# A change to a kernel

A Trainium2 kernel in raw Bass. Each change is traced through the code before it is run; then its result is given, and at the end why.

## The inputs

From the reference program:

~~~python
kernel_name = 'mk_seq_preln_d1_jaxref_r2_c3e78d'
~~~

The reference program's inputs, by name, type and shape:

~~~text
L0_attn_x: float32 [2, 8192, 512]
L0_attn_Wq: float32 [512, 512]
L0_attn_bq: float32 [512]
L0_attn_Wk: float32 [512, 512]
L0_attn_bk: float32 [512]
L0_attn_Wv: float32 [512, 512]
L0_attn_bv: float32 [512]
L0_attn_Wg1: float32 [512, 16]
L0_attn_bg1: float32 [16]
L0_attn_Wg2: float32 [16, 512]
L0_attn_bg2: float32 [512]
L0_ffn_router_w: float32 [64, 512]
L0_ffn_w_gate: float32 [64, 512, 384]
L0_ffn_w_up: float32 [64, 512, 384]
L0_ffn_w_down: float32 [64, 384, 512]
L0_ffn_ws_gate_up: float32 [512, 768]
L0_ffn_ws_down: float32 [384, 512]
~~~

## The kernel

This version passes the check below. Parts that the changes do not touch are left out, as marked.

~~~python
import math
from contextlib import ExitStack
import concourse.bass as bass
from concourse import mybir
ACT = mybir.ActivationFunctionType
ALU = mybir.AluOpType
AX = mybir.AxisListType
f32, f32r, bf16, i32 = mybir.dt.float32, mybir.dt.float32r, mybir.dt.bfloat16, mybir.dt.int32
P = 128
DIM = 512
KC = DIM // P
H, D = 16, 32
C = 64
# ... lines 14 to 17 left out
NTOK = BATCH * LEN
TB = 256
NT = TB // P
NCH = TB // C
NBLK = NTOK // TB
E, TOPK, CAP = 64, 8, 256
F = 384
FC = F // P
SLOTS = E * CAP
ST = CAP // P
# ... lines 28 to 30 left out
NEG = -3.0e38
NOWHERE = 32768
# ... lines 33 to 38 stand in the diff
           "X2Ta": 3, "X2Tb": 0, "RL": 1, "GU0": 2, "RLT": 3, "GU1": 0, "GU2": 1, "KTok0": 2, "KTok1": 0, "DK": 3,
           "DN0": 1, "DN1": 2}
JOBS = list(BANK_OF)
PROJECT = ["G1", "Qa", "G2a", "Qb", "G2b", "Ka", "Kb", "V0", "V1", "KTok0", "KTok1", "DK"]
class Event:
    def __init__(self, sem, n, early):
        self.sem, self.n, self.early = sem, n, early
    def after(self, block, k):
        return self.early + self.n * block + k + 1
class Turn:
    def __init__(self, pair, odd):
        self.pair, self.odd = pair, odd
    def value(self, event, k=None, back=0):
        k = event.n - 1 if k is None else k
        return self.pair * (2 * event.n) + event.after(self.odd - back, k)
    def next(self, n=1):
        return Turn(self.pair, self.odd + n)
    @property
    def buf(self):
        return self.odd % 2
def layer_kernel(nc, x, Wq, bq, Wk, bk, Wv, bv, Wg1, bg1, Wg2, bg2, router_w, w_gate, w_up, w_down,
                 ws_gate_up, ws_down, out):
    x_rows = x.rearrange("b l d -> (b l) d").rearrange("(n t p) d -> n p t d", t=NT, p=P)
    out_flat = out.rearrange("b l d -> (b l) d")
# ... lines 63 to 77 stand in the diff
            return ctx.enter_context(nc.sbuf_tensor(name, shape, dt))
        def sem(name):
            return ctx.enter_context(nc.semaphore(name))
        ident = sb("ident", [P, P])
# ... lines 82 to 90 stand in the diff
        wsgu = [sb(f"wsgu{i}", [P, KC, 2 * F], f32r) for i in "hl"]
        wsd = [sb(f"wsd{i}", [P, FC, DIM], f32r) for i in "hl"]
# ... lines 93 to 98 left out
        bvb = sb("bvb", [P, DIM])
        b1 = sb("b1", [GP, 1])
# ... lines 101 to 107 stand in the diff
        ve1 = sb("ve1", [P, NT])
        rs1 = sb("rs1", [P, NT])
        sh1 = sb("sh1", [P, NT])
        XN = sb("XN", [P, NT, DIM])
        XT = [sb(f"XT{i}", [P, KC, TB], f32r) for i in "hl"]
        z1 = sb("z1", [GP, TB])
        t1 = sb("t1", [GP, TB])
        s1 = sb("s1", [GP, TB])
        AL = sb("AL", [P, KC, TB])
        EX = sb("EX", [P, KC, TB])
# ... lines 118 to 124 left out
        S = sb("S", [P, KC, D])
        U = sb("U", [P, KC, D])
        R = sb("R", [P, NCH, KC, D])
        MX = [sb(f"MX{i}", [P, 8]) for i in range(2)]
        PR = [sb(f"PR{i}", [P, 8, C]) for i in range(2)]
# ... lines 130 to 143 left out
        PB = sb("PB", [P, NT, E])
        rsu = sb("rsu", [P, NT])
        rre = sb("rre", [P, NT])
        top = sb("top", [P, NT, 8])
# ... lines 148 to 162 stand in the diff
        bank = [ctx.enter_context(nc.psum_tensor(f"bank{i}", [P, 512], f32)) for i in range(GB)]
        sa = ctx.enter_context(nc.psum_tensor("sa", [P, 2, 512], f32))
        pt_bank = ctx.enter_context(nc.psum_tensor("pt_bank", [P, 512], f32))
        ot_bank = ctx.enter_context(nc.psum_tensor("ot_bank", [P, 512], f32))
        begun = sem("begun")
        consts_made = sem("consts_made")
# ... lines 169 to 175 stand in the diff
        w_low = sem("w_low")
        pool_chain = sem("pool_chain")
        pe_apart, dve_apart, pool_apart = (sem(f"{e}_apart") for e in ("pe", "dve", "pool"))
        primed = []
        def event(name, n=1):
            primed.append(Event(sem(name), n, n))
            return primed[-1]
# ... lines 183 to 190 stand in the diff
        xn_ready = event("xn_ready")
# ... lines 192 to 241 left out
        m_ready = event("m_ready")
# ... lines 243 to 249 stand in the diff
        hh_ready = event("hh_ready", 3)
# ... lines 251 to 254 left out
        READ = {"DK": (dk_used, 0), "G1": (g1_tanh, 1),
# ... lines 256 to 259 left out
                "RLT": (logits_shifted, 0), "GU0": (gu_ready, 0),
# ... lines 261 to 267 stand in the diff
            return [w[:, 0:chunks, i:i + TB] for i in range(0, width, TB)]
        stages = [QT[0], QT[1], KT[0], KT[1], QD, KD, V, X2, KTok, AL, EX]
        staged = []
        for w, src, chunks, width in ((wq, Wq, KC, DIM), (wk, Wk, KC, DIM), (wv, Wv, KC, DIM),
                                      (wsgu, ws_gate_up, KC, 2 * F), (wsd, ws_down, FC, DIM)):
# ... lines 273 to 284 left out
        def _(sp):
            def load_x(t):
                sp.dma_start(X[t.buf][:, :, :], x_rows[t.pair * 2 + t.odd, :, :, :]).then_inc(x_loaded.sem, 16)
            sp.wait_ge(begun, 1)
            load_x(Turn(0, 0))
            for (dst, _, _, src), come in zip(staged[:-1], piece_in):
                sp.dma_start(dst, src).then_inc(come, 16)
            sp.wait_ge(gate_clear, 1)
            sp.dma_start(wg1_f[:, :, 0:GH], Wg1.rearrange("(c p) n -> p c n", p=P)).then_inc(weights_in, 16)
            sp.dma_start(wg2[0:GH, :], Wg2).then_inc(weights_in, 16)
            sp.dma_start(rw, router_w).then_inc(weights_in, 16)
            for dst, src in ((bq4, bq), (bk4, bk), (b2, bg2)):
                sp.dma_start(dst[:, :], src.rearrange("(c p) -> p c", p=P)).then_inc(weights_in, 16)
# ... lines 298 to 305 stand in the diff
                    sp.dma_start(X[t.buf][:, :, :], x_rows[0, :, :, :]).then_inc(x_loaded.sem, 16)
                else:
                    load_x(Turn(t.pair, t.odd + 2))
                sp.wait_ge(rows_ready.sem, t.value(rows_ready))
# ... lines 310 to 315 stand in the diff
            end = NBLK // 2 - 1
            for odd in range(2):
                turn(Turn(end, odd), True)
# ... lines 319 to 324 stand in the diff
            def link(ins):
                links[0] += 1
                ins.then_inc(pool_chain, 1)
                pool.wait_ge(pool_chain, links[0])
            for ev in primed:
                pool.sem_inc(ev.sem, ev.early)
            pool.sem_inc(begun, 1)
# ... lines 332 to 338 stand in the diff
            link(nc.gpsimd.memset(causal[:, :], 0.0))
            for h in range(2):
                link(nc.gpsimd.affine_select(out=causal[h * C:(h + 1) * C, :], in_=causal[h * C:(h + 1) * C, :],
                                             compare_op=ALU.is_ge, fill=NEG, base=0, pattern=[[-1, C]],
                                             channel_multiplier=1))
            link(nc.gpsimd.memset(decay_mask[:, :], math.sqrt(D)))
            for h in range(2):
# ... lines 346 to 359 stand in the diff
            link(nc.gpsimd.memset(keep[:, 0:NBLK:NBLK // BATCH], 0.0))
            nc.gpsimd.memset(neg_half[:, :], -0.5).then_inc(consts_made, 1)
            pool.wait_ge(consts_made, 1)
# ... lines 363 to 371 left out
            def decayed_q(t):
# ... lines 373 to 376 left out
                nc.gpsimd.tensor_tensor(QD[:, :, :], QT[t.buf][:, :, :], EX[:, :, :], ALU.mult).then_inc(qd_half.sem, 1)
# ... lines 378 to 381 left out
                nc.gpsimd.tensor_tensor(first, first, bc(r, HC), ALU.mult).then_inc(qd_ready.sem, 1)
            def decayed_k(t):
# ... lines 384 to 387 left out
                apart(pool, pool_apart)
                nc.gpsimd.tensor_tensor(KD[:, :, :], KT[t.buf][:, :, :], AL[:, :, :], ALU.mult).then_inc(kd_half.sem, 1)
                pool.wait_ge(kd_half.sem, t.value(kd_half))
                apart(pool, pool_apart)
# ... lines 392 to 413 stand in the diff
                    for k in range(NT):
                        rstd2(t, k)
# ... lines 416 to 422 stand in the diff
                act.wait_ge(shift1_ready.sem, t.value(shift1_ready))
                act.wait_ge(xt_filled.sem, t.value(xt_filled, back=1))
                for k in range(NT):
                    ins = nc.scalar.activation(XN[:, k, :], X[t.buf][:, k, :], ACT.Identity, bias=sh1[:, k:k + 1],
                                               scale=rs1[:, k:k + 1])
                ins.then_inc(xn_ready.sem, 1)
# ... lines 429 to 434 left out
            def gate1(t):
                act.wait_ge(g1_filled.sem, t.value(g1_filled))
                act.wait_ge(s1_ready.sem, t.value(s1_ready, back=1))
                nc.scalar.activation(t1[:, :], bank_of("G1")[0:GP, 0:TB], ACT.Tanh, bias=b1h[:, :], scale=0.5).then_inc(g1_tanh.sem, 1)
                nc.scalar.activation(z1[:, :], bank_of("G1")[0:GP, 0:TB], ACT.Identity, bias=b1[:, :], scale=1.0).then_inc(g1_tanh.sem, 1)
# ... lines 440 to 459 left out
            def exp(t, u):
                b = u % 2
                act.wait_ge(max_ready.sem, t.value(max_ready, u))
                for j in range(8):
                    ins = nc.scalar.activation(PR[b][:, j, :], PR[b][:, j, :], ACT.Exp, bias=MX[b][:, j:j + 1], scale=1.0,
# ... lines 465 to 565 left out
        def _(pe):
            seen = []
            def take(job, t, jobs):
                at = jobs.index(job)
# ... lines 570 to 655 left out
            def scores(t, u):
                tile, half = divmod(u, 2)
                q, k, qd, kd = QT[t.buf], KT[t.buf], QD, KD
                def inter(rs):
                    for gl in range(2):
                        for cc in range(2):
                            at = (2 * tile + cc) * C
# ... lines 663 to 671 left out
                def intra():
                    for gl in range(2):
                        for cc in range(2):
                            at = (2 * tile + cc) * C
# ... lines 676 to 756 left out
            def turn_logits(t):
                b = take("RLT", t, JOBS)
                pe.wait_ge(lt_ready.sem, t.value(lt_ready))
                apart(pe, pe_apart)
                for tile in range(NT):
# ... lines 762 to 776 stand in the diff
                    for c in range(KC):
                        last = split_product(b[:, a * TB:(a + 1) * TB],
                                             both(wsgu, ALL, c, slice(a * F + m * P, a * F + (m + 1) * P)),
# ... lines 780 to 789 left out
            pe.wait_ge(consts_made, 1)
# ... lines 791 to 817 left out
            with pe.Fori(0, NBLK // 2) as pair:
                for odd in range(2):
# ... lines 820 to 866 left out
                    down(t, 1, (1, 2))
# ... lines 868 to 874 stand in the diff
                links[0] += 1
                t = links[1]
                dve.wait_ge(dve_chain, links[0] if t is None else t.pair * (2 * LINKS) + (START + t.odd * LINKS + links[0]))
            v = nc.vector
            def bc(ap, n):
                return ap.unsqueeze(2).to_broadcast([ap.shape[0], ap.shape[1], n])
            def mid(ap, n):
                return ap.unsqueeze(1).to_broadcast([ap.shape[0], n, ap.shape[1]])
            def segs(ap):
                return ap.rearrange("p c (s t) -> p (c s) t", t=HC)
            def norm1(t):
                dve.wait_ge(x_loaded.sem, t.value(x_loaded))
                for k in range(NT):
                    ins = v.bn_stats(st1[:, k, :], X[t.buf][:, k, :])
                link(ins)
                apart(dve, dve_apart)
                for k in range(NT):
                    ins = v.bn_aggr(mv1[:, k, :], st1[:, k, :])
                link(ins)
                v.tensor_scalar(ve1[:, :], mv1[:, :, 1], EPS, None, ALU.add).then_inc(var1_ready.sem, 1)
# ... lines 895 to 902 left out
            def decays(t):
# ... lines 904 to 907 left out
                for m in range(KC):
                    ins = v.tensor_tensor_scan(EX[:, m, :], EX[:, m, :], seg_start[:, :], 0.0, ALU.mult, ALU.add)
# ... lines 910 to 915 left out
            def inverse(t, m):
                ins = v.reciprocal(AL[:, m, :], AL[:, m, :])
# ... lines 918 to 927 left out
            def state(t, chunks):
                dve.wait_ge(dk_filled.sem, t.value(dk_filled))
                dve.wait_ge(ot_filled.sem, t.value(ot_filled, back=1))
                for c in chunks:
                    mid_f, end_f = FS[t.buf][:, :, c, 0], FS[t.buf][:, :, c, 1]
                    if c == 0:
                        ins = v.scalar_tensor_tensor(R[:, c, :, :], S[:, :, :], keep[:, bass.ds(t.pair * 2 + t.odd, 1)],
                                                     bc(mid_f, D), ALU.mult, ALU.mult)
                    else:
                        ins = v.tensor_tensor(R[:, c, :, :], S[:, :, :], bc(mid_f, D), ALU.mult)
# ... lines 938 to 940 left out
                    ins = v.tensor_tensor(U[:, :, :], R[:, c, :, :], dk, ALU.add)
# ... lines 942 to 998 left out
            def route_b(t):
# ... lines 1000 to 1004 left out
                for k in range(NT):
                    ins = v.max(top[:, k, :], PB[:, k, :])
                link(ins)
                apart(dve, dve_apart)
                for k in range(NT):
                    ins = v.match_replace(RP[:, k, :], top[:, k, :], PB[:, k, :], -1.0)
                link(ins)
                dve.wait_ge(pos_filled.sem, t.value(pos_filled, back=1))
                v.tensor_tensor(M[:, :, :], RP[:, :, :], PB[:, :, :], ALU.is_lt).then_inc(m_ready.sem, 1)
                dve.wait_ge(m_ready.sem, t.value(m_ready))
                link(v.tensor_tensor(PW[:, :, :], PB[:, :, :], M[:, :, :], ALU.mult))
                link(v.tensor_reduce(rsu[:, :], PW[:, :, :], AX.X, ALU.add))
                link(v.reciprocal(rre[:, :], rsu[:, :]))
# ... lines 1018 to 1041 stand in the diff
                v.tensor_tensor(XT[1][:, half, :], source.rearrange("p (a b) -> p a b", a=2),
                                XT[0][:, half, :].bitcast(f32), ALU.subtract).then_inc(ready.sem, 1)
# ... lines 1044 to 1049 left out
            def hidden(t, m):
# ... lines 1051 to 1054 left out
                v.scalar_tensor_tensor(WG[:, :], WG[:, :], 0.5, b[:, TB:2 * TB], ALU.mult, ALU.mult).then_inc(gu_ready.sem, 1)
            def hidden_low(t, m):
# ... lines 1057 to 1060 left out
                v.tensor_tensor(HT[1][:, m, :], WG[:, :], HT[0][:, m, :].bitcast(f32), ALU.subtract).then_inc(hl_ready.sem, 1)
            def total(t, k):
# ... lines 1063 to 1069 stand in the diff
            for i, (piece, high, low, _) in enumerate(staged):
                if i < len(piece_in):
                    dve.wait_ge(piece_in[i], 16)
                dve.wait_ge(w_high, i + 1)
                v.tensor_tensor(low, piece, high.bitcast(f32), ALU.subtract).then_inc(w_low, 1)
            dve.wait_ge(weights_in, 16 * WEIGHT_DMAS)
            dve.wait_ge(rw_ready, 1)
            v.tensor_tensor(rwT[1][:, :, :], bank[0][:, 0:KC * E].rearrange("p (a b) -> p a b", a=KC),
                            rwT[0][:, :, :].bitcast(f32), ALU.subtract).then_inc(w_low, 1)
# ... lines 1079 to 1094 left out
            with dve.Fori(0, NBLK // 2) as pair:
                for odd in range(2):
# ... lines 1097 to 1137 left out
                    xt_low(t.next(2))
                    route_b(t)
                    total(t, 0)
# ... lines 1141 to 1147 stand in the diff
            return ctx.enter_context(nc.sbuf_tensor(name, shape, dt))
# ... lines 1149 to 1155 stand in the diff
        XG = [sb(f"XG{i}", [P, ST, ROW + 1]) for i in range(2)]
        XH = [sb(f"XH{i}", [P, KC, CAP], f32r) for i in range(2)]
        XL = [sb(f"XL{i}", [P, KC, CAP], f32r) for i in range(2)]
        row_at = [sb(f"row_at{i}", [P, ST], i32) for i in range(2)]
        sum_at = sb("sum_at", [P, ST], i32)
# ... lines 1161 to 1166 left out
        HL = sb("HL", [P, FC, CAP], f32r)
# ... lines 1168 to 1170 left out
        def event(name, n=1):
# ... lines 1172 to 1182 stand in the diff
        gathered = [sem(f"rows_gathered{i}") for i in range(2)]
        sums_in = Event(sem("sums_gathered"), 16 * ST, 0)
        sums_out = Event(sem("sums_scattered"), 16 * ST, 0)
# ... lines 1186 to 1197 left out
        block = ctx.enter_context(nc.Block())
# ... lines 1199 to 1205 stand in the diff
                        sp.wait_ge(wl_ready.sem, split.value(wl_ready, (1, 3, 6)[i]))
                    sp.dma_start(WS[t.buf][:, i * WPART:(i + 1) * WPART].rearrange("p (c n) -> p c n", c=chunks),
                                 src.rearrange("e (c p) n -> e p c n", p=P)[e, :, :, :]).then_inc(w_in[t.buf], 16)
            for odd in range(2):
                load(Turn(0, odd), odd)
# ... lines 1211 to 1216 left out
            sp.wait_ge(w_in[0], 48 * (E // 2 + 1))
            sp.wait_ge(w_in[1], 48 * (E // 2))
        @block.gpsimd
        def _(pool):
            for ev in primed:
                pool.sem_inc(ev.sem, ev.early)
            pool.sem_inc(begun, 1)
            nc.gpsimd.memset(ident[:, :], 0.0).then_inc(ident_made, 1)
# ... lines 1225 to 1234 stand in the diff
                    nc.gpsimd.indirect_dma_start(
                        out=XG[t.buf][:, k, 0:ROW], out_offset=None, in_=norm_dram,
# ... lines 1237 to 1243 stand in the diff
                    nc.gpsimd.indirect_dma_start(
                        out=OG[:, k, :], out_offset=None, in_=out_flat,
                        in_offset=bass.IndirectOffsetOnAxis(ap=sum_at[:, k:k + 1], axis=0), bounds_check=NTOK - 1,
                        oob_is_err=False).then_inc(sums_in.sem, 16)
            def store_sums(t):
                for k in range(ST):
                    pool.wait_ge(sum_ready.sem, t.value(sum_ready, k))
                    apart(pool, pool_apart)
                    nc.gpsimd.indirect_dma_start(
                        out=out_flat, out_offset=bass.IndirectOffsetOnAxis(ap=sum_at[:, k:k + 1], axis=0),
                        in_=OG[:, k, :], in_offset=None, bounds_check=NTOK - 1,
# ... lines 1255 to 1263 stand in the diff
                    pool.wait_ge(xe_filled.sem, t.value(xe_filled))
# ... lines 1265 to 1275 stand in the diff
                for k in range(ST):
                    act.wait_ge(xe_filled.sem, t.value(xe_filled, k))
                    nc.scalar.activation(XH[t.buf][:, :, k * P:(k + 1) * P], bank[TURN[k]][:, :].rearrange("p (c s) -> p c s", c=KC),
                                         ACT.Copy).then_inc(xh_ready.sem, 1)
            def split_high(t, i):
                if i == 0:
                    act.wait_ge(w_in[t.buf], t.pair * 48 + 48 * (t.odd // 2 + 1))
                cols = PIECES[i]
                nc.scalar.activation(WH[t.buf][:, cols], WS[t.buf][:, cols], ACT.Copy).then_inc(wh_ready.sem, 1)
# ... lines 1285 to 1307 left out
        def _(pe):
# ... lines 1309 to 1317 left out
            with pe.Fori(0, E // 2) as pair:
                for odd in range(2):
# ... lines 1320 to 1322 left out
                    for m in range(FC):
                        pe.wait_ge(hf_ready.sem, t.value(hf_ready, m, back=1))
                        for a in range(2):
                            for c in range(KC):
                                at = a * WPART + c * F + m * P
# ... lines 1328 to 1334 left out
                    for m, k in ((0, 0), (1, 0), (0, 1), (1, 1), (2, 0), (2, 1)):
# ... lines 1336 to 1339 left out
                        at = 2 * WPART + m * DIM
                        high, low = HH[:, m, k * P:(k + 1) * P], HL[:, m, k * P:(k + 1) * P]
                        for i, (h, w) in enumerate(((high, WH), (high, WL), (low, WH))):
                            last = nc.tensor.matmul(bank[DOWN[k]][:, :], h, w[odd][:, at:at + DIM],
# ... lines 1344 to 1346 left out
        @block.vector
# ... lines 1348 to 1354 stand in the diff
            def take_weights(t):
                dve.wait_ge(gathered[t.buf], t.pair * (16 * ST) + 16 * ST * (t.odd // 2 + 1))
                v.tensor_copy(WC[t.buf][:, :], XG[t.buf][:, :, bass.ds(t.pair * 2 + (DIM + t.odd), 1)]
                              .rearrange("p k o -> p (k o)")).then_inc(wc_ready.sem, 1)
                dve.wait_ge(wc_ready.sem, t.value(wc_ready))
            def split_low(t, i):
                dve.wait_ge(wh_ready.sem, t.value(wh_ready, i))
                cols = PIECES[i]
                v.tensor_tensor(WL[t.buf][:, cols], WS[t.buf][:, cols], WH[t.buf][:, cols].bitcast(f32),
                                ALU.subtract).then_inc(wl_ready.sem, 1)
            def xl(t):
                for k in range(ST):
                    dve.wait_ge(xh_ready.sem, t.value(xh_ready, k))
                    part = slice(k * P, (k + 1) * P)
                    v.tensor_tensor(XL[t.buf][:, :, part], bank[TURN[k]][:, :].rearrange("p (c s) -> p c s", c=KC),
                                    XH[t.buf][:, :, part].bitcast(f32), ALU.subtract).then_inc(xl_ready.sem, 1)
            def hidden_low(t, m):
                dve.wait_ge(hh_ready.sem, t.value(hh_ready, m))
# ... lines 1373 to 1382 stand in the diff
                    for m in range(FC):
                        dve.wait_ge(gu_tanh.sem, t.value(gu_tanh, m))
                        b = bank[HID[m]]
                        v.scalar_tensor_tensor(WG[:, :], TG[:, :], 1.0, b[:, 0:CAP], ALU.add, ALU.mult).then_inc(wg_ready, 1)
                        dve.wait_ge(wg_ready, pair * 6 + (3 * odd + m + 1))
                        dve.wait_ge(hl_ready.sem, t.value(hl_ready, m, back=1))
                        v.scalar_tensor_tensor(HF[:, m, :], WG[:, :], 0.5, b[:, CAP:2 * CAP], ALU.mult,
                                               ALU.mult).then_inc(hf_ready.sem, 1)
                        dve.wait_ge(hf_ready.sem, t.value(hf_ready, m))
                        if m < 2:
                            split_low(t.next(), 2 * m)
                        hidden_low(t, m)
                        if m < 2:
                            split_low(t.next(), 2 * m + 1)
                    xl(t.next())
# ... lines 1398 to 1403 stand in the diff
                        v.scalar_tensor_tensor(OG[:, k, :], bank[DOWN[k]][:, :], WC[odd][:, k:k + 1], OG[:, k, :], ALU.mult,
                                               ALU.add).then_inc(sum_ready.sem, 1)
# ... lines 1406 to 1423 left out
~~~

## The check

Each version is built for the chip and then run in the instruction-level simulator with its race detector on. The run must end, and the outputs must be finite and agree with the reference within bounds. A version can fail by a data race, a semaphore race, a deadlock, NaN or inf, wrong values, a read of memory that it has not written, or a refusal by the build. The simulator fills memory that was never written with NaN and refuses most reads of bytes that still belong to an earlier tile. The race detector takes semaphore waits and drains, with what follows from them, as order. Queue order serves between TensorE's matmuls and transposes, except in the row-tile case below; on another engine it does not order a compute instruction's write after an earlier compute instruction's read, whatever the distance. It also counts as data races, when nothing orders them, two engines on one PSUM bank and 32-partition quadrant, reads included; two matmuls from different row tiles of one tiling mode into one bank and quadrant; and two Pool instructions in which different Q7 cores both read or both write the same 16 partitions, the cores being counted from each operand's start partition. A wait on an engine's compute instruction covers its earlier compute instructions. Most reads of SBUF or PSUM bytes last written under another tensor's name are refused, padding included.

## Change 1, to the kernel above

~~~diff
--- before.py
+++ after.py
@@ -33,6 +33,8 @@
 GB = 4
 WPART = KC * F
 WCOLS = 3 * WPART
+AHEAD = 3
+EARLY = (slice(0, AHEAD + 1), slice(AHEAD + 1, E))
 PIECES = ([slice(i * WPART // 2, (i + 1) * WPART // 2) for i in range(4)]
           + [slice(2 * WPART + i * DIM, 2 * WPART + (i + 1) * DIM) for i in range(FC)])
 BANK_OF = {"G1": 0, "Qa": 1, "G2a": 2, "Qb": 3, "G2b": 0, "Ka": 1, "Kb": 2, "ATr0": 3, "V0": 0, "V1": 1, "ATr1": 2,
@@ -63,15 +65,16 @@
     out_rows = out_flat.rearrange("(n t p) d -> n p t d", t=NT, p=P)
     norm_dram = nc.dram_tensor("norm_rows", (NTOK, ROW), f32, kind="Internal").ap()
     norm_rows = norm_dram.rearrange("(n t p) d -> n p t d", t=NT, p=P)
-    table_dram = nc.dram_tensor("slot_tokens", (SLOTS, 1), i32, kind="Internal").ap()
+    counts_dram = nc.dram_tensor("token_counts", (E * NBLK, TB), bf16, kind="Internal").ap()
+    ends_dram = nc.dram_tensor("block_ends", (E, NBLK), f32, kind="Internal").ap()
     with nc.allow_non_contiguous_dma(reason="small weights and per-row pieces"):
         phase_tokens(nc, x_rows, Wq, bq, Wk, bk, Wv, bv, Wg1, bg1, Wg2, bg2, router_w,
-                     ws_gate_up, ws_down, out_rows, norm_rows, table_dram)
-        phase_experts(nc, w_gate, w_up, w_down, out_flat, norm_dram, table_dram)
+                     ws_gate_up, ws_down, out_rows, norm_rows, counts_dram, ends_dram)
+        phase_experts(nc, w_gate, w_up, w_down, out_flat, norm_dram, counts_dram, ends_dram)
 def apart(engine, done):
     engine.sem_inc(done, 1)
 def phase_tokens(nc, x_rows, Wq, bq, Wk, bk, Wv, bv, Wg1, bg1, Wg2, bg2, router_w, ws_gate_up,
-                 ws_down, out_rows, norm_rows, table_dram):
+                 ws_down, out_rows, norm_rows, counts_dram, ends_dram):
     ctx = ExitStack()
     with ctx:
         def sb(name, shape, dt=f32):
@@ -82,9 +85,7 @@
         causal = sb("causal", [P, C])
         decay_mask = sb("decay_mask", [P, P])
         seg_start = sb("seg_start", [P, TB])
-        before = sb("before", [P, P], bf16)
-        ones_b = sb("ones_b", [P, P], bf16)
-        slot_base = sb("slot_base", [P, E])
+        upto = sb("upto", [P, TB], bf16)
         neg_half = sb("neg_half", [P, NT])
         keep = sb("keep", [P, NBLK + 1])
         wq, wk, wv = ([sb(f"{n}{i}", [P, KC, DIM], f32r) for i in "hl"] for n in ("wq", "wk", "wv"))
@@ -101,7 +102,6 @@
         b1h = sb("b1h", [GP, 1])
         b2 = sb("b2", [P, KC])
         b2h = sb("b2h", [P, KC])
-        nowhere = sb("nowhere", [P, SLOTS // P], i32)
         X = [sb(f"X{i}", [P, NT, DIM]) for i in range(2)]
         st1 = sb("st1", [P, NT, 6])
         mv1 = sb("mv1", [P, NT, 2])
@@ -148,15 +148,8 @@
         RP = sb("RP", [P, NT, E])
         M = sb("M", [P, NT, E], bf16)
         PW = sb("PW", [P, NT, E])
-        PO = sb("PO", [P, NT, E])
-        VA = sb("VA", [P, NT, E])
-        T1 = sb("T1", [P, NT, E])
-        T2 = sb("T2", [P, NT, E])
-        carry = sb("carry", [P, E])
-        key8 = sb("key8", [P, NT, 8])
-        slot8 = sb("slot8", [P, NT, 8], i32)
-        tokf = sb("tokf", [P, NT])
-        toki = sb("toki", [P, NT], i32)
+        CT = [sb(f"CT{i}", [E, TB], bf16) for i in range(2)]
+        ends = sb("ends", [E, NBLK + 1])
         TG = sb("TG", [P, TB])
         WG = sb("WG", [P, TB])
         HT = [sb(f"HT{i}", [P, FC, TB], f32r) for i in "hl"]
@@ -169,7 +162,7 @@
         consts_done = sem("consts_done")
         gate_clear = sem("gate_clear")
         weights_in = sem("weights_in")
-        table_clear = sem("table_clear")
+        ends_stored = sem("ends_stored")
         rw_turned = sem("rw_turned")
         rw_ready = sem("rw_ready")
         w_high = sem("w_high")
@@ -183,8 +176,7 @@
         x_loaded = event("x_loaded", 16)
         rows_stored = event("rows_stored", 16)
         out_stored = event("out_stored", 16)
-        scattered = Event(sem("scattered"), 16 * TOPK * NT, 0)
-        slots_used = event("slots_used")
+        counts_stored = event("counts_stored", 16)
         var1_ready = event("var1_ready")
         rstd1_ready = event("rstd1_ready")
         shift1_ready = event("shift1_ready")
@@ -243,7 +235,7 @@
         rows_ready = event("rows_ready")
         pos_filled = event("pos_filled")
         pos_used = event("pos_used")
-        slots_ready = event("slots_ready")
+        counts_ready = event("counts_ready")
         gu_filled = event("gu_filled", 3)
         gu_tanh = event("gu_tanh", 3)
         gu_ready = event("gu_ready", 3)
@@ -261,7 +253,7 @@
                 "GU1": (gu_ready, 1), "GU2": (gu_ready, 2), "DN0": (out_ready, 0), "DN1": (out_ready, 1)}
         XT_BANK = (sa[:, 0, :], pt_bank[:, :])
         S_COLS, A_COLS = slice(0, 4 * C), slice(4 * C, 8 * C)
-        POS_COLS = slice(2 * P, 2 * P + 3 * E)
+        COUNTS = ot_bank[0:E, 2 * P:2 * P + TB]
         def bank_of(job):
             return bank[BANK_OF[job]]
         def pieces_of(w, chunks, width):
@@ -298,8 +290,7 @@
             sp.dma_start(b1[0:GH, :], bg1.rearrange("(p o) -> p o", o=1)).then_inc(weights_in, 16)
             sp.dma_start(bvb[:, :], bv.rearrange("(o n) -> o n", o=1).to_broadcast([P, DIM])).then_inc(weights_in, 16)
             load_x(Turn(0, 1))
-            sp.wait_ge(consts_made, 1)
-            sp.dma_start(table_dram.rearrange("(p c) o -> p (c o)", p=P), nowhere[:, :]).then_inc(table_clear, 16)
+            block_counts = counts_dram.rearrange("(e n) t -> n e t", n=NBLK)
             def turn(t, last):
                 sp.wait_ge(x2_ready.sem, t.value(x2_ready))
                 if last:
@@ -310,6 +301,8 @@
                 sp.dma_start(norm_rows[t.pair * 2 + t.odd, :, :, :], XR[:, :, :]).then_inc(rows_stored.sem, 16)
                 sp.wait_ge(out_ready.sem, t.value(out_ready))
                 sp.dma_start(out_rows[t.pair * 2 + t.odd, :, :, :], X2[:, :, :]).then_inc(out_stored.sem, 16)
+                sp.wait_ge(counts_ready.sem, t.value(counts_ready))
+                sp.dma_start(block_counts[t.pair * 2 + t.odd, :, :], CT[t.buf][:, :]).then_inc(counts_stored.sem, 16)
             with sp.Fori(0, NBLK // 2 - 1) as pair:
                 for odd in range(2):
                     turn(Turn(pair, odd), False)
@@ -319,6 +312,10 @@
             sp.wait_ge(x_loaded.sem, 16 * (NBLK + 3))
             sp.wait_ge(rows_stored.sem, 16 * (NBLK + 1))
             sp.wait_ge(out_stored.sem, 16 * (NBLK + 1))
+            sp.wait_ge(counts_stored.sem, 16 * (NBLK + 1))
+            sp.wait_ge(pos_used.sem, NBLK + 1)
+            sp.dma_start(ends_dram, ends[:, 1:NBLK + 1]).then_inc(ends_stored, 16)
+            sp.wait_ge(ends_stored, 16)
         @block.gpsimd
         def _(pool):
             links = [0]
@@ -332,7 +329,6 @@
             nc.gpsimd.memset(wg1_f, 0.0)
             nc.gpsimd.memset(wg2[:, :], 0.0)
             nc.gpsimd.memset(b1[:, :], 0.0).then_inc(gate_clear, 1)
-            link(nc.gpsimd.memset(nowhere[:, :], NOWHERE))
             link(nc.gpsimd.memset(ident[:, :], 0.0))
             link(nc.gpsimd.affine_select(out=ident[:, :], in_=ident[:, :], compare_op=ALU.not_equal, fill=1.0,
                                          base=0, pattern=[[-1, P]], channel_multiplier=1))
@@ -346,14 +342,9 @@
                 link(nc.gpsimd.affine_select(out=decay_mask[h * C:(h + 1) * C, :],
                                              in_=decay_mask[h * C:(h + 1) * C, :], compare_op=ALU.is_gt,
                                              fill=0.0, base=0, pattern=[[0, 2], [1, C]], channel_multiplier=-1))
-            link(nc.gpsimd.memset(before[:, :], 1.0))
-            link(nc.gpsimd.affine_select(out=before[:, :], in_=before[:, :], compare_op=ALU.is_gt, fill=0.0,
+            link(nc.gpsimd.memset(upto[:, :], 1.0))
+            link(nc.gpsimd.affine_select(out=upto[:, 0:P], in_=upto[:, 0:P], compare_op=ALU.is_ge, fill=0.0,
                                          base=0, pattern=[[1, P]], channel_multiplier=-1))
-            link(nc.gpsimd.memset(ones_b[:, :], 1.0))
-            link(nc.gpsimd.iota(slot_base[:, :], pattern=[[2, E]], base=0, channel_multiplier=0,
-                                allow_small_or_imprecise_dtypes=True))
-            link(nc.gpsimd.iota(tokf[:, :], pattern=[[P, NT]], base=0, channel_multiplier=1,
-                                allow_small_or_imprecise_dtypes=True))
             link(nc.gpsimd.memset(seg_start[:, :], 0.0))
             link(nc.gpsimd.memset(seg_start[:, :].rearrange("p (s t) -> p s t", t=HC)[:, :, 0:1], 1.0))
             link(nc.gpsimd.memset(keep[:, :], 1.0))
@@ -392,22 +383,10 @@
                 first = KD[:, :, :].rearrange("p c (n s) -> p (c n) s", s=C)[:, :, 0:HC]
                 m = FS[t.buf][:, :, :, 0].rearrange("p c n -> p (c n)")
                 nc.gpsimd.tensor_tensor(first, first, bc(m, HC), ALU.mult).then_inc(kd_ready.sem, 1)
-            def scatter(t):
-                pool.wait_ge(slots_ready.sem, t.value(slots_ready))
-                apart(pool, pool_apart)
-                for tile in range(NT):
-                    for k in range(TOPK):
-                        nc.gpsimd.indirect_dma_start(
-                            out=table_dram, out_offset=bass.IndirectOffsetOnAxis(ap=slot8[:, tile, k:k + 1], axis=0),
-                            in_=toki[:, tile:tile + 1], in_offset=None, bounds_check=SLOTS - 1,
-                            oob_is_err=False).then_inc(scattered.sem, 16)
-                pool.wait_ge(scattered.sem, t.value(scattered))
-                pool.sem_inc(slots_used.sem, 1)
             rstd1(Turn(0, 0))
             decayed_q(Turn(0, 0))
             decayed_k(Turn(0, 0))
             rstd1(Turn(0, 1))
-            pool.wait_ge(table_clear, 16)
             with pool.Fori(0, NBLK // 2) as pair:
                 for odd in range(2):
                     t = Turn(pair, odd)
@@ -416,7 +395,6 @@
                     rstd1(t.next(2))
                     decayed_k(t.next())
                     decayed_q(t.next())
-                    scatter(t)
         @block.scalar
         def _(act):
             def normalise(t):
@@ -762,15 +740,11 @@
                     last = nc.tensor.transpose(b[:, tile * E:(tile + 1) * E], LT[:, tile * P:(tile + 1) * P], ident[0:E, 0:E])
                 last.then_inc(rlt_filled.sem, 1)
             def positions(t):
-                b = ot_bank[:, POS_COLS]
                 pe.wait_ge(m_ready.sem, t.value(m_ready))
                 pe.wait_ge(pos_used.sem, t.value(pos_used, back=1))
                 pe.wait_ge(ot_evac.sem, t.value(ot_evac))
-                nc.tensor.matmul(b[:, 0:E], before[:, :], M[:, 0, :], start=True, stop=True)
-                nc.tensor.matmul(b[:, E:2 * E], ones_b[:, :], M[:, 0, :], start=True, stop=False)
-                nc.tensor.matmul(b[:, E:2 * E], before[:, :], M[:, 1, :], start=False, stop=True)
-                nc.tensor.matmul(b[:, 2 * E:3 * E], ones_b[:, :], M[:, 0, :], start=True, stop=False)
-                nc.tensor.matmul(b[:, 2 * E:3 * E], ones_b[:, :], M[:, 1, :], start=False, stop=True).then_inc(pos_filled.sem, 1)
+                nc.tensor.matmul(COUNTS[:, :], M[:, 0, :], upto[:, :], start=True, stop=False)
+                nc.tensor.matmul(COUNTS[:, P:TB], M[:, 1, :], upto[:, 0:P], start=False, stop=True).then_inc(pos_filled.sem, 1)
             def gate_up(t, m):
                 b = take(f"GU{m}", t, JOBS)
                 for a in range(2):
@@ -868,7 +842,7 @@
                     positions(t)
         @block.vector
         def _(dve):
-            LINKS = 47
+            LINKS = 39
             links = [0, None]
             def link(ins):
                 ins.then_inc(dve_chain, 1)
@@ -1018,24 +992,13 @@
                 v.tensor_tensor(XR[:, :, DIM:ROW], PW[:, :, :], bc(rre[:, :], E), ALU.mult).then_inc(rows_ready.sem, 1)
             def route_c(t):
                 dve.wait_ge(pos_filled.sem, t.value(pos_filled))
-                b = ot_bank[:, POS_COLS]
-                link(v.tensor_tensor(PO[:, :, :], b[:, 0:NT * E].rearrange("p (a b) -> p a b", a=NT), mid(carry[:, :], NT), ALU.add))
-                v.tensor_tensor(carry[:, :], carry[:, :], b[:, NT * E:(NT + 1) * E], ALU.add).then_inc(pos_used.sem, 1)
-                v.scalar_tensor_tensor(VA[:, :, :], PO[:, :, :], float(CAP), M[:, :, :], ALU.is_lt, ALU.mult)
-                link(v.tensor_scalar(T1[:, :, :], PO[:, :, :], float(P), float(P * P - 1), ALU.is_ge, ALU.mult))
-                link(v.scalar_tensor_tensor(T2[:, :, :], PO[:, :, :], float(P), T1[:, :, :], ALU.mult, ALU.subtract))
-                link(v.tensor_tensor(T1[:, :, :], T2[:, :, :], mid(slot_base[:, :], NT), ALU.add))
-                link(v.tensor_scalar(T2[:, :, :], T1[:, :, :], -1.0, float(NOWHERE), ALU.mult, ALU.add))
-                link(v.tensor_tensor(T1[:, :, :], T2[:, :, :], VA[:, :, :], ALU.mult))
+                dve.wait_ge(pos_used.sem, t.value(pos_used, back=1))
+                dve.wait_ge(counts_stored.sem, t.value(counts_stored, back=2))
                 apart(dve, dve_apart)
-                for k in range(NT):
-                    ins = v.max(key8[:, k, :], T1[:, k, :])
-                link(ins)
-                dve.wait_ge(slots_used.sem, t.value(slots_used, back=1))
-                v.tensor_copy(toki[:, :], tokf[:, :])
-                v.tensor_scalar(slot8[:, :, :], key8[:, :, :], -1.0, float(NOWHERE), ALU.mult, ALU.add).then_inc(slots_ready.sem, 1)
-                dve.wait_ge(slots_ready.sem, t.value(slots_ready))
-                link(v.tensor_scalar(tokf[:, :], tokf[:, :], float(TB), None, ALU.add))
+                before = ends[:, bass.ds(t.pair * 2 + t.odd, 1)]
+                v.tensor_scalar(CT[t.buf][:, :], COUNTS, before, float(CAP), ALU.add, ALU.min).then_inc(counts_ready.sem, 1)
+                v.tensor_tensor(ends[:, bass.ds(t.pair * 2 + (t.odd + 1), 1)], COUNTS[:, TB - 1:TB], before,
+                                ALU.add).then_inc(pos_used.sem, 1)
             def low_part(filled, ready, t, k, source):
                 dve.wait_ge(filled.sem, t.value(filled, k))
                 half = slice(2 * k, 2 * k + 2)
@@ -1063,7 +1026,7 @@
                 dve.wait_ge(dn_filled.sem, t.value(dn_filled, k))
                 v.tensor_tensor(X2[:, k, :], bank_of(f"DN{k}")[:, :], X2[:, k, :], ALU.add).then_inc(out_ready.sem, 1)
             v.memset(sa[:, :, :], 0.0)
-            v.memset(carry[:, :], 0.0)
+            v.memset(ends[:, :], 0.0)
             v.memset(S[:, :, :], 0.0).then_inc(consts_done, 1)
             dve.wait_ge(consts_done, 1)
             dve.wait_ge(consts_made, 1)
@@ -1141,7 +1104,7 @@
                     total(t, 1)
                     route_c(t)
                     assert links[0] == LINKS, links[0]
-def phase_experts(nc, w_gate, w_up, w_down, out_flat, norm_dram, table_dram):
+def phase_experts(nc, w_gate, w_up, w_down, out_flat, norm_dram, counts_dram, ends_dram):
     ctx = ExitStack()
     with ctx:
         def sb(name, shape, dt=f32):
@@ -1149,7 +1112,18 @@
         def sem(name):
             return ctx.enter_context(nc.semaphore(name))
         ident = sb("ident2", [P, P])
-        tokens = sb("tokens", [P, ST * (E + 2)], i32)
+        tokens = sb("tokens", [P, E + AHEAD, ST], i32)
+        ENDS = sb("ENDS", [P, E, NBLK])
+        PAST = sb("PAST", [P, E, NBLK], bf16)
+        slot_no = sb("slot_no", [P, ST])
+        first_row = sb("first_row", [P, E + AHEAD])
+        blocks = sb("blocks", [P, E + AHEAD, ST])
+        count_rows = sb("count_rows", [P, E + AHEAD, ST], i32)
+        first_token = sb("first_token", [P, E + AHEAD, ST])
+        count_at = [sb(f"count_at{i}", [P, ST], i32) for i in range(2)]
+        CR = [sb(f"CR{i}", [P, ST, TB], bf16) for i in range(2)]
+        BELOW = sb("BELOW", [P, ST, TB], bf16)
+        in_block = sb("in_block", [P, ST])
         WS = [sb(f"WS{i}", [P, WCOLS]) for i in range(2)]
         WH = [sb(f"WH{i}", [P, WCOLS], f32r) for i in range(2)]
         WL = [sb(f"WL{i}", [P, WCOLS], f32r) for i in range(2)]
@@ -1172,11 +1146,19 @@
             primed.append(Event(sem(name), n, n))
             return primed[-1]
         ident_made = sem("ident_made")
-        table_in = sem("table_in")
-        pool_apart = sem("pool_apart2")
+        ends_in = [sem(f"ends_in{i}") for i in range(2)]
+        slots_numbered = sem("slots_numbered")
+        rows_known = sem("rows_known")
+        list_chain = sem("list_chain")
+        pool_apart, dve_apart = sem("pool_apart2"), sem("dve_apart2")
         cleared = sem("cleared")
         begun = sem("begun2")
         w_in = [sem(f"expert_weights_in{i}") for i in range(2)]
+        count_at_ready = event("count_at_ready")
+        counts_in = [sem(f"counts_gathered{i}") for i in range(2)]
+        below_ready = event("below_ready")
+        in_block_ready = event("in_block_ready")
+        listed = event("listed")
         row_at_ready = event("row_at_ready")
         sum_at_ready = event("sum_at_ready")
         wc_ready = event("wc_ready")
@@ -1199,7 +1181,10 @@
         @block.sync
         def _(sp):
             sp.wait_ge(begun, 1)
-            sp.dma_start(tokens[:, 0:ST * E], table_dram.rearrange("(p c) o -> p (c o)", p=P)).then_inc(table_in, 16)
+            for i, experts in enumerate(EARLY):
+                row = ends_dram[experts, :].rearrange("e n -> (e n)").rearrange("(o n) -> o n", o=1)
+                sp.dma_start(ENDS[:, experts, :].rearrange("p e n -> p (e n)"),
+                             row.to_broadcast([P, row.shape[1]])).then_inc(ends_in[i], 16)
             def load(t, e, split=None):
                 for i, (src, chunks) in enumerate(((w_gate, KC), (w_up, KC), (w_down, FC))):
                     if split:
@@ -1225,10 +1210,25 @@
             pool.wait_ge(ident_made, 1)
             nc.gpsimd.affine_select(out=ident[:, :], in_=ident[:, :], compare_op=ALU.not_equal, fill=1.0,
                                     base=0, pattern=[[-1, P]], channel_multiplier=1).then_inc(ident_made, 1)
-            pool.wait_ge(table_in, 16)
+            nc.gpsimd.iota(slot_no[:, :], pattern=[[P, ST]], base=0, channel_multiplier=1,
+                           allow_small_or_imprecise_dtypes=True).then_inc(slots_numbered, 1)
+            nc.gpsimd.iota(first_row[:, :], pattern=[[NBLK, E + AHEAD]], base=0, channel_multiplier=0,
+                           allow_small_or_imprecise_dtypes=True).then_inc(slots_numbered, 1)
             pool.wait_ge(cleared, 1)
+            def gather_counts(t):
+                nc.gpsimd.tensor_copy(count_at[t.buf][:, :], count_rows[:, bass.ds(t.pair * 2 + t.odd, 1), :]
+                                      .rearrange("p o k -> p (o k)")).then_inc(count_at_ready.sem, 1)
+                pool.wait_ge(count_at_ready.sem, t.value(count_at_ready))
+                apart(pool, pool_apart)
+                for k in range(ST):
+                    nc.gpsimd.indirect_dma_start(
+                        out=CR[t.buf][:, k, :], out_offset=None, in_=counts_dram,
+                        in_offset=bass.IndirectOffsetOnAxis(ap=count_at[t.buf][:, k:k + 1], axis=0),
+                        bounds_check=E * NBLK - 1, oob_is_err=False).then_inc(counts_in[t.buf], 16)
             def gather_rows(t):
-                nc.gpsimd.tensor_copy(row_at[t.buf][:, :], tokens[:, bass.ds(t.pair * (2 * ST) + t.odd * ST, ST)]).then_inc(row_at_ready.sem, 1)
+                pool.wait_ge(listed.sem, t.value(listed))
+                nc.gpsimd.tensor_copy(row_at[t.buf][:, :], tokens[:, bass.ds(t.pair * 2 + t.odd, 1), :]
+                                      .rearrange("p o k -> p (o k)")).then_inc(row_at_ready.sem, 1)
                 pool.wait_ge(row_at_ready.sem, t.value(row_at_ready))
                 apart(pool, pool_apart)
                 for k in range(ST):
@@ -1237,7 +1237,8 @@
                         in_offset=bass.IndirectOffsetOnAxis(ap=row_at[t.buf][:, k:k + 1], axis=0), bounds_check=NTOK - 1,
                         oob_is_err=False).then_inc(gathered[t.buf], 16)
             def gather_sums(t):
-                nc.gpsimd.tensor_copy(sum_at[:, :], tokens[:, bass.ds(t.pair * (2 * ST) + t.odd * ST, ST)]).then_inc(sum_at_ready.sem, 1)
+                nc.gpsimd.tensor_copy(sum_at[:, :], tokens[:, bass.ds(t.pair * 2 + t.odd, 1), :]
+                                      .rearrange("p o k -> p (o k)")).then_inc(sum_at_ready.sem, 1)
                 pool.wait_ge(sum_at_ready.sem, t.value(sum_at_ready))
                 apart(pool, pool_apart)
                 for k in range(ST):
@@ -1255,9 +1256,14 @@
                         oob_is_err=False).then_inc(sums_out.sem, 16)
                 pool.wait_ge(sums_out.sem, t.value(sums_out))
                 apart(pool, pool_apart)
+            pool.wait_ge(rows_known, 1)
+            gather_counts(Turn(0, 0))
+            gather_counts(Turn(0, 1))
             gather_rows(Turn(0, 0))
+            gather_counts(Turn(0, 2))
             gather_sums(Turn(0, 0))
             gather_rows(Turn(0, 1))
+            pool.wait_ge(rows_known, 2)
             with pool.Fori(0, E // 2) as pair:
                 for odd in range(2):
                     t = Turn(pair, odd)
@@ -1265,11 +1271,14 @@
                     pool.wait_ge(wc_ready.sem, t.value(wc_ready))
                     pool.wait_ge(gathered[t.buf], t.pair * (16 * ST) + 16 * ST)
                     gather_rows(Turn(pair, odd + 2))
+                    gather_counts(Turn(pair, odd + AHEAD))
                     store_sums(t)
                     gather_sums(t.next())
             pool.wait_ge(gathered[0], 16 * ST * (E // 2 + 1))
             pool.wait_ge(gathered[1], 16 * ST * (E // 2 + 1))
             pool.wait_ge(sums_in.sem, 16 * ST * (E + 1))
+            pool.wait_ge(counts_in[0], 16 * ST * (E // 2 + 2))
+            pool.wait_ge(counts_in[1], 16 * ST * (E // 2 + 1))
         @block.scalar
         def _(act):
             def xh(t):
@@ -1348,7 +1357,36 @@
         def _(dve):
             v = nc.vector
             wg_ready = sem("wg_ready")
-            v.memset(tokens[:, ST * E:], NOWHERE)
+            def link(ins, so_far):
+                ins.then_inc(list_chain, 1)
+                dve.wait_ge(list_chain, so_far)
+            def find_blocks(i, so_far):
+                experts, n = EARLY[i], EARLY[i].stop - EARLY[i].start
+                dve.wait_ge(ends_in[i], 16)
+                dve.wait_ge(slots_numbered, 2)
+                apart(dve, dve_apart)
+                for k in range(ST):
+                    link(v.tensor_scalar(PAST[:, experts, :], ENDS[:, experts, :], slot_no[:, k:k + 1], None, ALU.is_le),
+                         so_far + 2 * k + 1)
+                    link(v.tensor_reduce(blocks[:, experts, k], PAST[:, experts, :], AX.X, ALU.add), so_far + 2 * k + 2)
+                v.tensor_scalar(first_token[:, experts, :], blocks[:, experts, :], float(TB), None, ALU.mult)
+                v.tensor_tensor(count_rows[:, experts, :], blocks[:, experts, :],
+                                first_row[:, experts].unsqueeze(2).to_broadcast([P, n, ST]), ALU.add).then_inc(rows_known, 1)
+            def list_tokens(t):
+                dve.wait_ge(counts_in[t.buf], t.pair * (16 * ST) + 16 * ST * (t.odd // 2 + 1))
+                for k in range(ST):
+                    ins = v.tensor_scalar(BELOW[:, k, :], CR[t.buf][:, k, :], slot_no[:, k:k + 1], None, ALU.is_le)
+                ins.then_inc(below_ready.sem, 1)
+                dve.wait_ge(below_ready.sem, t.value(below_ready))
+                v.tensor_reduce(in_block[:, :], BELOW[:, :, :], AX.X, ALU.add).then_inc(in_block_ready.sem, 1)
+                dve.wait_ge(in_block_ready.sem, t.value(in_block_ready))
+                at = bass.ds(t.pair * 2 + t.odd, 1)
+                v.tensor_tensor(tokens[:, at, :].rearrange("p o k -> p (o k)"), in_block[:, :],
+                                first_token[:, at, :].rearrange("p o k -> p (o k)"), ALU.add).then_inc(listed.sem, 1)
+            for i in range(2):
+                v.memset(CR[i][:, :, :], 0.0)
+            v.memset(count_rows[:, E:, :], NOWHERE)
+            v.memset(first_token[:, E:, :], float(NOWHERE))
             v.memset(OG[:, :, :], 0.0)
             v.memset(XG[1][:, :, :], 0.0)
             v.memset(XG[0][:, :, :], 0.0).then_inc(cleared, 1)
@@ -1373,10 +1411,15 @@
                 if m == 0:
                     dve.wait_ge(dn_filled.sem, t.value(dn_filled, back=1))
                 v.tensor_tensor(HL[:, m, :], HF[:, m, :], HH[:, m, :].bitcast(f32), ALU.subtract).then_inc(hl_ready.sem, 1)
+            find_blocks(0, 0)
+            for e in range(2):
+                list_tokens(Turn(0, e))
             for i in range(len(PIECES)):
                 split_low(Turn(0, 0), i)
+            list_tokens(Turn(0, 2))
             xl(Turn(0, 0))
             take_weights(Turn(0, 0))
+            find_blocks(1, 2 * ST)
             with dve.Fori(0, E // 2) as pair:
                 for odd in range(2):
                     t = Turn(pair, odd)
@@ -1398,6 +1441,7 @@
                     for i in range(4, len(PIECES)):
                         split_low(t.next(), i)
                     take_weights(t.next())
+                    list_tokens(t.next(AHEAD))
                     dve.wait_ge(sums_in.sem, t.value(sums_in))
                     for k in range(ST):
                         dve.wait_ge(dn_filled.sem, t.value(dn_filled, k))
~~~

### Trace

1. The hunks in order.
   - Constants: adds `AHEAD = 3` and `EARLY` = experts 0..3 and 4..63.
   - DRAM: `table_dram` goes; `counts_dram` (E*NBLK, TB) bf16 and `ends_dram` (E, NBLK) come.
   - Token SBUF: drops `before`, `ones_b`, `slot_base`, `nowhere`, `carry`, the slot tiles and `tokf`/`toki`; adds `upto`, `CT[2]`, `ends`.
   - Token semaphores: drops `table_clear`, `scattered`, `slots_used`, `slots_ready`; adds `ends_stored`, `counts_stored`, `counts_ready`. `COUNTS` is ot_bank partitions 0..63, columns 256..511.
   - SP stores `CT`, then `ends`. Pool loses the scatter and makes `upto`. PE makes two matmuls in `positions`. DVE rewrites `route_c`; `LINKS` goes from 47 to 39.
   - Expert phase: new tables, `find_blocks`, `list_tokens`, `gather_counts`, their semaphores, and a new `tokens` layout [P, 67, 2].

2. Matmul values. `upto[:, 0:P]` keeps 1 where column - partition >= 0, and columns 128..255 stay 1. The first matmul gives inclusive counts of tile 0 in columns 0..127 and its total in 128..255. The second adds tile 1's inclusive counts on columns 128..255 with `start=False`. The Trainium skill's PSUM page says the first matmul sets the bits of the columns it writes, so the second adds. The output is 256 fp32, 1 KiB, ending exactly at column 512. `COUNTS[:, TB-1:TB]` is the block total.

3. Does the start clear live OT partials? `pe.wait_ge(ot_evac.sem, t.value(ot_evac))` precedes it, so OT has been evacuated. The OT matmul lines are left out. `pos_used` back=1 guards the previous COUNTS reads: its increment rides on the second DVE reader, and a wait on it covers the first.

4. `route_c` arithmetic. `CT = min(COUNTS + before, 256)`: integers up to 256 are exact in bf16. `ends` column n+1 = total + column n. Column 0 comes from `v.memset(ends...)`, waited through `consts_done`. DVE reads PSUM as a single tensor input and writes SBUF: legal. The [64,1] pointer scalar is fp32.

5. Is `ends[n]` read stale on the same engine? `pos_used` value is 2*pair+odd+2; back=1 gives 1, 2, 3 for n = 0, 1, 2. With the priming 1 and one increment per block, n=1 waits for block 0's write. That closes it. SP's final `NBLK + 1` matches.

6. `counts_stored` back=2: 32*pair + 16 + 16*(odd-2) + 16 = 0, 16, 32 for n = 0, 1, 2. Priming gives 16, so n=2 waits for store 0. Could store 1's increments fill the 32? SP does not wait on `counts_stored` between the two stores, and the DMA page warns about two DMAs in flight on one semaphore, so a possible fault stays here. What lies between them: store 1 is issued only after `x2_ready`, `rows_ready`, `out_ready` and `counts_ready` of block 1, with load 3 between. DVE reaches `route_c(2)` after `xt_low` of block 4, whose load was issued behind store 1 on the same SP queue. These are HWDGE transfers of one queue, and `x_loaded` already carries loads 0 and 1 together with only `gate_clear` between them. That leaves chip-level looseness, with some evidence that the check accepts a semaphore shared by SP transfers in such a place, since `norm1(0)` waits for 32 on `x_loaded`. The shared semaphore remains the main residual risk.

7. LINKS. Removed links: PO, T1, T2, T1, T2, T1, key8, tokf = 8. 47-8 = 39, none added. The assert holds.

8. Deadlock in the token phase? SP turn t ends at `counts_ready(t)`. That needs `route_c(t)`, which needs `positions(t)` and store t-2. The load of t+2 is issued at the start of SP turn t, before that wait. No cycle. The removed `table_clear` and `slots_used` waits guarded only removed buffers.

9. DRAM layout. Row e*NBLK+n through "(e n) t -> n e t". Stores total 16*(NBLK+1) with priming, as waited. `ends[:, 1:NBLK+1]` is stored and `ends_stored` waited, so the expert phase reads written bytes.

10. `find_blocks`. Slot s = p + 128k. `ENDS <= s` summed gives the index of the block holding rank s. `list_chain` runs 1..4, then 5..8 with `so_far` 4. `PAST` for k=1 is rewritten after the reduce for k=0 has been waited on. Reduces read bf16 and write fp32. `slot_no` and `first_row` are covered by `slots_numbered` 2; `ENDS` by its own semaphore per part.

11. Empty slots. blocks = NBLK gives first_token NTOK, so the token is at least NTOK and gather and scatter both skip it by `bounds_check=NTOK - 1`. Its count row is the next expert's, which is harmless; for expert 63 it is E*NBLK, out of bounds and skipped, leaving `CR` with zeros from the memset or older finite counts. Experts 64..66 take 32768 from the memsets, ordered by `cleared`.

12. `list_tokens`. The number of counts <= s is the offset of rank s's token in its block, at most 255 when real. For s = 255 the cap 256 still exceeds s. Tokens = first_token + offset, matching the former order and CAP cut.

13. Counts on `counts_in`. e=0 waits 32, e=2 waits 64. In the loop, (pair, odd 0) next 3 waits 32*pair+64 on buffer 1, being gather number pair+2; odd 1 next 3 waits 32*pair+96 on buffer 0, number pair+3. Last: expert 66 is gather 34 of buffer 0, expert 65 is 33 of buffer 1; the final waits agree. Indices reach 66 in 67 rows.

14. Does `gather_counts(Turn(0, 2))` overwrite `CR[0]` while e=0 is read? `gather_rows(Turn(0, 0))` first waits `listed(0)`, after the BELOW reads. In the loop, `gather_rows(t+2)` waits `listed(t+2)`, which covers list t+1, before the gather for t+3 reuses that buffer and its `count_at`. Closed, and no two gathers of one buffer overlap.

15. DVE reuse. `BELOW` is rewritten after `in_block_ready` is waited. `in_block` is rewritten after the next `below_ready` wait, which covers the preceding token add. `first_token` writes precede `count_rows`' `rows_known`, which Pool waits on before the gathers DVE waits for; experts 4 and up follow `rows_known` 2.

16. Expert deadlock? DVE turn t waits for counts t+3, issued by Pool in turn t after `listed(t+2)`, done in DVE turn t-1 or, for t=0, before the loop. Pool's `store_sums(t)` comes after that issue. `find_blocks(1)` needs the ENDS DMA and `take_weights(0)`, whose rows are already issued. No cycle. `gather_sums(t+1)` reads tokens already listed.

17. Forecast: no fault certain on any schedule was found. The riskiest new access is the `CT` rewrite two blocks after its store; it is closed by `dve.wait_ge(counts_stored.sem, t.value(counts_stored, back=2))`, with the shared-semaphore doubt of step 6 left. A pass is expected.

Verdict before the run: it passes the check (chance of passing: 81 in 100).

### Result

The version passed the check. It also gave the right result on a Trainium2 chip.

## Why change 1 passed

A near version failed with a semaphore race:

~~~text
SemaphoreRace: DVE (I-4234) waits for semaphore $209 counts_gathered >= 32, which can be met by Pool (I-3591) (incremented it to 16), Pool (I-3594) (incremented it to 32) and also by Pool (I-3600) (incremented it to 48), Pool (I-3603) (incremented it to 64): on hardware the wait may pass after either.
~~~

From that version to this one:

~~~diff
--- before.py
+++ after.py
@@ -1156,5 +1156,5 @@
         w_in = [sem(f"expert_weights_in{i}") for i in range(2)]
         count_at_ready = event("count_at_ready")
-        counts_in = Event(sem("counts_gathered"), 16 * ST, 0)
+        counts_in = [sem(f"counts_gathered{i}") for i in range(2)]
         below_ready = event("below_ready")
         in_block_ready = event("in_block_ready")
@@ -1225,5 +1225,5 @@
                         out=CR[t.buf][:, k, :], out_offset=None, in_=counts_dram,
                         in_offset=bass.IndirectOffsetOnAxis(ap=count_at[t.buf][:, k:k + 1], axis=0),
-                        bounds_check=E * NBLK - 1, oob_is_err=False).then_inc(counts_in.sem, 16)
+                        bounds_check=E * NBLK - 1, oob_is_err=False).then_inc(counts_in[t.buf], 16)
             def gather_rows(t):
                 pool.wait_ge(listed.sem, t.value(listed))
@@ -1278,5 +1278,6 @@
             pool.wait_ge(gathered[1], 16 * ST * (E // 2 + 1))
             pool.wait_ge(sums_in.sem, 16 * ST * (E + 1))
-            pool.wait_ge(counts_in.sem, 16 * ST * (E + AHEAD))
+            pool.wait_ge(counts_in[0], 16 * ST * (E // 2 + 2))
+            pool.wait_ge(counts_in[1], 16 * ST * (E // 2 + 1))
         @block.scalar
         def _(act):
@@ -1373,5 +1374,5 @@
                                 first_row[:, experts].unsqueeze(2).to_broadcast([P, n, ST]), ALU.add).then_inc(rows_known, 1)
             def list_tokens(t):
-                dve.wait_ge(counts_in.sem, t.value(counts_in))
+                dve.wait_ge(counts_in[t.buf], t.pair * (16 * ST) + 16 * ST * (t.odd // 2 + 1))
                 for k in range(ST):
                     ins = v.tensor_scalar(BELOW[:, k, :], CR[t.buf][:, k, :], slot_no[:, k:k + 1], None, ALU.is_le)
~~~

The easiest place to break is the count gathers. Pool issues `gather_counts(Turn(0, 0))` and `gather_counts(Turn(0, 1))` back to back, each as two DMAs of +16. The only wait between them is for the copy into `count_at`, not for the DMAs of gather 0. The near version put all four on one semaphore. DVE's first wait there was for 32. The message lists Pool raising `counts_gathered` to 16 and 32, and then to 48 and 64. The first pair is likely gather 0 and the second gather 1, so the wait can pass before gather 0 has landed. The message says that the wait may pass after either, and the Trainium skill's DMA page gives the remedy: one semaphore per in-flight slot.

The passing line is `.then_inc(counts_in[t.buf], 16)`, with DVE waiting on `counts_in[t.buf]` for `t.pair * (16 * ST) + 16 * ST * (t.odd // 2 + 1)`. The first waits are 32 on buffer 0, 32 on buffer 1, then 64 on buffer 0.

Splitting helps only if one buffer never has two gathers open. `gather_rows` first does `pool.wait_ge(listed.sem, t.value(listed))`. Gather 2 therefore follows list 0, and inside the loop gather t+3 follows `listed(t+2)`, hence list t+1, the last user of that buffer. The two DMAs of one gather share a semaphore, but DVE waits for their full 32. The final waits, 32*34 on buffer 0 and 32*33 on buffer 1, cover all 67 gathers.

The trace in hindsight. The forecast was right. Steps 13 and 14 decided it: the per-buffer totals, and the `listed` wait that keeps two gathers of one buffer apart. The trace did not say that a single semaphore would have raced, and step 17 ranked the `CT` rewrite above this place. Step 6 rested on an inference, drawn from `x_loaded` in the passing version, that the check accepts a semaphore shared by SP transfers in such a place. The result settles only that the checker accepts the shared `counts_stored`. The right chip result is one run and does not prove that store 1 can never fill the count for store 0. Step 3 leaned on OT matmul lines that are left out.

To carry over. When a change issues Pool gathers ahead into alternating buffers, check that each in-flight buffer has its own semaphore, and that a wait reached from the consumer separates two gathers of the same buffer.
